# A change to a kernel

A Trainium2 kernel in raw Bass. Each change is traced through the code before it is run; then its result is given, and at the end why.

## The inputs

From the reference program:

~~~python
kernel_name = 'mk_decoder_postln_d1_seqx_r8_f72ed7'
~~~

The reference program's inputs, by name, type and shape:

~~~text
x: float32 [16, 64, 128]
ctx_1024: float32 [16, 64, 128]
L0_attn_W1: float32 [128, 384]
L0_attn_b1: float32 [384]
L0_attn_W2: float32 [128, 128]
L0_attn_b2: float32 [128]
L0_xattn_wq: float32 [128, 128]
L0_xattn_bq: float32 [128]
L0_xattn_wk: float32 [128, 128]
L0_xattn_bk: float32 [128]
L0_xattn_wv: float32 [128, 128]
L0_xattn_bv: float32 [128]
L0_xattn_wo: float32 [128, 128]
L0_xattn_bo: float32 [128]
L0_ffn_norm1_w: float32 [128]
L0_ffn_Wq: float32 [128, 128]
L0_ffn_Wk: float32 [128, 32]
L0_ffn_Wv: float32 [128, 32]
L0_ffn_Wo: float32 [128, 128]
L0_ffn_norm2_w: float32 [128]
L0_ffn_router_w: float32 [128, 8]
L0_ffn_router_b: float32 [8]
L0_ffn_W1: float32 [8, 128, 512]
L0_ffn_b1: float32 [8, 512]
L0_ffn_W2: float32 [8, 128, 512]
L0_ffn_b2: float32 [8, 512]
L0_ffn_W3: float32 [8, 512, 128]
L0_ffn_b3: float32 [8, 128]
~~~

## The kernel

This version passes the check below. Parts that the changes do not touch are left out, as marked.

~~~python
from contextlib import ExitStack
import numpy as np
import concourse.bass as bass
# ... lines 4 to 9 stand in the diff
P = 128
D = 128
S = 64
B = 16
NT = B * S // P
HD = 8
NP = 8
FF = 512
NE = 8
# ... lines 19 to 28 stand in the diff
        def sb(name, shape, dt=F32):
            return ctx.enter_context(nc.sbuf_tensor(name, shape, dt))
        def sem(name):
            return ctx.enter_context(nc.semaphore(name))
        bank = [ctx.enter_context(nc.psum_tensor(f"bank{i}", [P, 512], F32)) for i in range(8)]
        ps_score = [bank[0], bank[1]]
        ps_pt = [bank[2], bank[3]]
        ps_xt, ps_qkv, ps_o, ps_y = bank[4], bank[5], bank[6], bank[7]
        ps_v = ps_xt[:, 2 * P:3 * P]
        cst = sb("cst", [P, C_END])
        ident = cst[:, C_ID:C_ID + P]
        fold2 = cst[:, C_I2:C_I2 + S]
        mask_a = cst[:, C_MA:C_MA + 2]
        mask_p = cst[:, C_M8:C_M8 + NP]
# ... lines 43 to 55 stand in the diff
        w_q = sb("w_q", [P, 3, D])
        w_k = sb("w_k", [P, 3, D])
        w_v = sb("w_v", [P, 3, D])
# ... lines 59 to 66 left out
        q2 = sb("q2", [P, 3, 2, 2, S])
        kt = sb("kt", [P, 2, P])
        k2 = sb("k2", [P, 3, 2, NP, S])
        vbd = sb("vbd", [P, 4, 2, 4, 2, 17])
        s_sb = sb("s_sb", [P, 2, 512])
        p_sb = sb("p_sb", [P, 2, 512])
        pt_sb = sb("pt_sb", [P, 2, 512])
        smax = sb("smax", [P, 2, NP])
        rsum = sb("rsum", [P, 2, 2 * NP])
        o_sb = sb("o_sb", [P, 2, 2, NP, 2, HD])
        ot_sb = sb("ot_sb", [P, 2, P])
        res = sb("res", [P, 2, D])
        stats = sb("stats", [P, 2, 6])
        mv = sb("mv", [P, 2, 2])
        rstd = sb("rstd", [P, 2, 4])
        half_neg = sb("half_neg", [P, 1])
        rope_a = sb("rope_a", [P, D])
        rope_b = sb("rope_b", [P, D])
        sq = sb("sq", [P, D])
        w1 = sb("w1", [P, NE, FF])
        w2 = sb("w2", [P, NE, FF])
        w3 = sb("w3", [P, NE, 4, D])
        rw = sb("rw", [P, NE])
        rb = sb("rb", [P, NE])
        b_raw = sb("b_raw", [NE, 2 * FF + D])
# ... lines 92 to 114 stand in the diff
        in_ctx = sem("in_ctx")
        in_w = sem("in_w")
        in_wx = sem("in_wx")
        in_b = sem("in_b")
        in_w3rd = sem("in_w3rd")
        in_moe = sem("in_moe")
        in_brow = sem("in_brow")
        out_done = sem("out_done")
        c_base = sem("c_base")
# ... lines 124 to 126 left out
        c_zero = sem("c_zero")
        c_bqa = sem("c_bqa")
        c_rope = sem("c_rope")
# ... lines 130 to 135 stand in the diff
        pe_s = sem("pe_s")
        pe_pt = sem("pe_pt")
        pe_o = sem("pe_o")
# ... lines 139 to 153 left out
        d_res = sem("d_res")
        d_st = sem("d_st")
# ... lines 156 to 159 left out
        d_xm = sem("d_xm")
        g_k2 = sem("g_k2")
        g_rs = sem("g_rs")
# ... lines 163 to 182 stand in the diff
        def cnt_rs(n):
            return n + 1 if n < NT else (NT + 2 * (n - NT + 1) if n < 2 * NT else 3 * NT + (n - 2 * NT + 1))
        @block.sync
        def _(sp):
            tiles = "(t c) s e -> (c s) t e"
            sp.dma_start(x_tok[:, :, :], t_in["x"].rearrange(tiles, c=2)).then_inc(in_x, 16)
            sp.dma_start(w_raw[:, :], t_in["L0_attn_W1"]).then_inc(in_w, 16)
            sp.dma_start(w_o[:, 0, :], t_in["L0_attn_W2"]).then_inc(in_w, 16)
            b1 = t_in["L0_attn_b1"].rearrange("(h c d) -> c h d", c=3, d=HD)
            for c in range(3):
                sp.dma_start(bias_col[:, 0, c:c + 1], b1[c].rearrange("h (d u) -> h d u", u=1)).then_inc(in_b, 16)
            for c, n in enumerate(("bq", "bk", "bv")):
                sp.dma_start(bias_col[:, 1, c:c + 1],
                             t_in["L0_xattn_" + n].rearrange("(d u) -> d u", u=1)).then_inc(in_b, 16)
            sp.dma_start(c_tok[:, :, :], t_in["ctx_1024"].rearrange(tiles, c=2)).then_inc(in_ctx, 16)
            sp.dma_start(w1[:, :, :], t_in["L0_ffn_W1"].rearrange("e d f -> d e f")).then_inc(in_moe, 16)
            sp.dma_start(w2[:, :, :], t_in["L0_ffn_W2"].rearrange("e d f -> d e f")).then_inc(in_moe, 16)
            for e in range(NE):
                sp.dma_start(w3[:, e, :, :],
                             t_in["L0_ffn_W3"][e].rearrange("(c f) d -> f c d", f=P)).then_inc(in_moe, 16)
            sp.dma_start(rw[:, :], t_in["L0_ffn_router_w"]).then_inc(in_moe, 16)
            sp.dma_start(rb[:, :], t_in["L0_ffn_router_b"].rearrange("(a e) -> a e", a=1)
                         .to_broadcast([P, NE])).then_inc(in_moe, 16)
# ... lines 206 to 211 stand in the diff
            sp.wait_ge(out_done, 16 * NT)
        MOE_LOADS = 16 * (2 + NE + 2)
        @block.gpsimd
        def _(pool):
            g = nc.gpsimd
            g.memset(half_neg[:, :], -0.5).then_inc(c_half, 1)
# ... lines 218 to 223 left out
            pool.wait_ge(c_zero, 6)
            for s in range(3):
                for a in range(2):
                    g.tensor_tensor(bias_qa[:, s, a:a + 1], bias_col[:, s, 0:1], mask_a[:, a:a + 1],
                                    ALU.mult).then_inc(c_bqa, 1)
            def first_residual():
                pool.wait_ge(in_x, 16)
                pool.wait_ge(in_w3rd, 16 * 11)
                g.tensor_tensor(res_b[:, 0, :, :], x_tok[:, :, :],
                                bias_row[:, 0:1, :].to_broadcast([P, NT, D]), ALU.add).then_inc(c_resb, 1)
            def late_setup():
                g.tensor_tensor(rope_c[:, :], cst[:, C_COS:C_COS + D], w_norm[:, 0, :], ALU.mult).then_inc(c_rope, 1)
                g.tensor_tensor(rope_s[:, :], cst[:, C_SIN:C_SIN + D], w_norm[:, 0, :], ALU.mult).then_inc(c_rope, 1)
                for i, w in enumerate((w_k, w_v)):
                    g.tensor_copy(w[:, 2, :].rearrange("e (g r d) -> e g r d", r=4, d=HD),
                                  wkv_raw[:, i, :].rearrange("e (g u d) -> e g u d", u=1, d=HD)
# ... lines 240 to 252 stand in the diff
                    pool.wait_ge(pe_s, 2 * (n - 2))
                g.tensor_tensor(
                    k2[:, n % 3, :, :, :],
                    kt[:, n % 2, :].rearrange("c (b u k) -> c b u k", b=2, u=1).to_broadcast([P, 2, NP, S]),
                    mask_p.rearrange("c (v p u) -> c v p u", v=1, u=1).to_broadcast([P, 2, NP, S]),
                    ALU.mult).then_inc(g_k2, 1)
            links = [0]
            def link():
                links[0] += 1
                pool.wait_ge(g_rq, links[0])
            def row_scale(n):
                s, i = n // NT, n % 2
                r = rstd[:, i, :]
                if s < 2:
# ... lines 267 to 271 left out
                    g.tensor_scalar(r[:, 0:1], mv[:, i, 1:2], LN_EPS, None, ALU.add).then_inc(g_rq, 1)
                    link()
                    g.tensor_tensor(r[:, 1:2], r[:, 0:1], half_neg[:, :], ALU.pow).then_inc(g_rs, 1)
                    if s == 1:
                        pool.wait_ge(g_rs, cnt_rs(n) - 1)
                        g.tensor_tensor(r[:, 2:3], r[:, 1:2], r[:, 1:2], ALU.mult).then_inc(g_rq, 1)
                        link()
                        g.tensor_tensor(r[:, 2:3], r[:, 2:3], mv[:, i, 1:2], ALU.mult).then_inc(g_rq, 1)
                        link()
                        g.tensor_scalar(r[:, 2:3], r[:, 2:3], RMS_EPS, None, ALU.add).then_inc(g_rq, 1)
                        link()
                        g.tensor_tensor(r[:, 3:4], r[:, 2:3], half_neg[:, :], ALU.pow).then_inc(g_rs, 1)
                else:
                    pool.wait_ge(a_sq, n - 2 * NT + 1)
                    pool.wait_ge(d_ra, 2 * NT)
                    if n - 2 >= 2 * NT:
                        pool.wait_ge(d_xm, n - 2 - 2 * NT + 1)
                    g.tensor_scalar(r[:, 0:1], rstd_sum(n), 1.0 / D, RMS_EPS, ALU.mult, ALU.add).then_inc(g_rq, 1)
                    link()
                    g.tensor_tensor(r[:, 1:2], r[:, 0:1], half_neg[:, :], ALU.pow).then_inc(g_rs, 1)
            def add_bias(n):
# ... lines 293 to 298 stand in the diff
            for it in range(STEPS + 3):
                if it >= 3:
                    row_scale(it - 3)
                if it + 2 < STEPS:
                    expand_keys(it + 2)
                if it >= 4:
                    add_bias(it - 4)
                if it == 3:
                    late_setup()
# ... lines 308 to 318 stand in the diff
            def turn(o, i, idn):
                return mm(o, i, idn, start=True, stop=True, is_transpose=True)
            def turn_x(n):
# ... lines 322 to 332 left out
                src = (x_tok, x1, xr)[s]
                m = turn(ps_xt[:, 0:P], src[:, t, :], ident)
                if s == 1:
                    m = turn(ps_xt[:, P:2 * P], c_tok[:, t, :], ident)
                m.then_inc(pe_xt, 1)
            def project(n):
# ... lines 339 to 353 left out
                mm(ps_v, kv, w_v[:, s, :], start=True, stop=True).then_inc(pe_qkv, 1)
            def scores(n, b):
# ... lines 356 to 362 left out
                mm(ps_score[b][:, :], q2[:, i, b, :, :].rearrange("c a q -> c (a q)"),
                   k2[:, i, b, :, :].rearrange("c p k -> c (p k)"), start=False, stop=True).then_inc(pe_s, 1)
            def turn_p(n, b):
# ... lines 366 to 369 left out
                for j in range(4):
                    k = turn(ps_pt[b][:, j * P:(j + 1) * P], p_sb[:, b, j * P:(j + 1) * P], ident)
                k.then_inc(pe_pt, 1)
            def values(n, b):
# ... lines 374 to 379 left out
                for j in range(4):
                    c = b * 136 + j * 34
                    k = mm(ps_o[:, c:c + 34], pt_sb[:, b, j * P:(j + 1) * P],
                           vbd[:, i, b, j, :, :].rearrange("k p c -> k (p c)"), start=True, stop=True)
                k.then_inc(pe_o, 1)
            def turn_o(n):
                i = n % 2
                pe.wait_ge(d_o, 2 * (n + 1))
                if n >= 1:
                    pe.wait_ge(d_res, n)
                for b in range(2):
                    k = mm(ps_y[:, b * S:(b + 1) * S], o_sb[:, i, b, :, :, :].rearrange("q p a d -> q (p a d)"),
                           fold2, start=True, stop=True)
                k.then_inc(pe_ot, 1)
            def out_proj(n):
# ... lines 395 to 400 stand in the diff
            pe.wait_ge(in_wx, 64)
            for c in range(4):
                k = turn(ps_pt[0][:, c * P:(c + 1) * P], wx_raw[:, c, :], ident)
# ... lines 404 to 408 left out
            for it in range(STEPS + 2):
                if it < STEPS:
                    scores(it, 0)
                    scores(it, 1)
                if it + 2 < STEPS:
                    turn_x(it + 2)
                if 1 <= it <= STEPS:
                    turn_p(it - 1, 0)
                    turn_p(it - 1, 1)
                if it + 2 < STEPS:
                    project(it + 2)
                if 2 <= it:
                    turn_o(it - 2)
                if 1 <= it <= STEPS:
                    values(it - 1, 0)
# ... lines 424 to 475 stand in the diff
            act.dma_start(cst[:, :], consts).then_inc(in_cst, 16)
            for c, n in enumerate(("wq", "wk", "wv", "wo")):
                act.dma_start(wx_raw[:, c, :], t_in["L0_xattn_" + n]).then_inc(in_wx, 16)
            for r, n in ((bias_row[:, 0, :], "L0_attn_b2"), (bias_row[:, 1, :], "L0_xattn_bo"),
                         (w_norm[:, 0, :], "L0_ffn_norm1_w"), (w_norm[:, 1, :], "L0_ffn_norm2_w")):
                act.dma_start(r, t_in[n].rearrange("(a e) -> a e", a=1).to_broadcast([P, D])).then_inc(in_w3rd, 16)
# ... lines 482 to 485 left out
            act.dma_start(b_raw[:, 0:FF], t_in["L0_ffn_b1"]).then_inc(in_w3rd, 16)
            act.dma_start(b_raw[:, FF:2 * FF], t_in["L0_ffn_b2"]).then_inc(in_w3rd, 16)
            act.dma_start(b_raw[:, 2 * FF:], t_in["L0_ffn_b3"]).then_inc(in_w3rd, 16)
            def copy_xt(n):
# ... lines 490 to 493 left out
                A(xt[:, n % 2, 0:w, :].rearrange("c x t -> c (x t)"), ps_xt[:, 0:w * P], ACT.Copy).then_inc(a_xt, 1)
            def copy_qk(n):
# ... lines 496 to 503 left out
                A(kt[:, i, :], ps_qkv[:, P:2 * P], ACT.Identity, bias=bias_col[:, s, 1:2]).then_inc(a_k, 1)
# ... lines 505 to 507 left out
            def exponent(n, b):
# ... lines 509 to 512 left out
                A(p_sb[:, b, :], s_sb[:, b, :], ACT.Exp, scale=SCALE).then_inc(a_p, 1)
            def copy_pt(n, b):
# ... lines 515 to 518 left out
                A(pt_sb[:, b, :], ps_pt[b][:, :], ACT.Copy).then_inc(a_pt, 1)
            def copy_ot(n):
# ... lines 521 to 524 left out
                A(ot_sb[:, n % 2, :], ps_y[:, 0:P], ACT.Identity, bias=bias_col[:, s, 2:3]).then_inc(a_ot, 1)
            def square(n):
                t = n - 2 * NT
                act.wait_ge(d_res, n + 1)
# ... lines 529 to 532 left out
                A(sq[:, :], h3[:, t, :], ACT.Square, accum_out=mv[:, n % 2, 0:1]).then_inc(a_sq, 1)
# ... lines 534 to 537 left out
            for c, w in enumerate((w_q, w_k, w_v, w_o)):
                k = A(w[:, 1, :], ps_pt[0][:, c * P:(c + 1) * P], ACT.Copy)
# ... lines 540 to 542 left out
            for it in range(STEPS + 3):
                if it - 3 >= 2 * NT:
                    square(it - 3)
                if it + 2 < STEPS:
                    copy_xt(it + 2)
                if it < STEPS:
                    exponent(it, 0)
                if 1 <= it <= STEPS:
                    copy_pt(it - 1, 0)
                    copy_pt(it - 1, 1)
                if it < STEPS:
                    exponent(it, 1)
                if 2 <= it < STEPS + 2:
# ... lines 556 to 579 stand in the diff
            def row_max(n, b):
                m = 2 * n + b
                dve.wait_ge(pe_s, m + 1)
                if m >= 2:
                    dve.wait_ge(d_s, m - 1)
                v.tensor_reduce(smax[:, b, :], ps_score[b][:, :].rearrange("q (p k) -> q p k", k=S),
                                AX.X, ALU.max).then_inc(d_mx, 1)
            def minus_max(n, b):
# ... lines 588 to 591 left out
                v.tensor_tensor(s_sb[:, b, :].rearrange("q (p k) -> q p k", k=S),
                                ps_score[b][:, :].rearrange("q (p k) -> q p k", k=S),
                                smax[:, b, :].rearrange("q (p u) -> q p u", u=1).to_broadcast([P, NP, S]),
                                ALU.subtract).then_inc(d_s, 1)
            def copy_v(n):
                i = n % 4
                dve.wait_ge(pe_qkv, n + 1)
                if n == 0:
                    dve.wait_ge(c_zero, 6)
                if n >= 4:
                    dve.wait_ge(pe_o, 2 * (n - 3))
                for b in range(2):
                    for p2 in range(2):
                        v.tensor_copy(vbd[p2 * S:(p2 + 1) * S, i, b, :, p2, 0:16],
                                      ps_v[b * S:(b + 1) * S, :]
                                      .rearrange("k (j p c) -> k j p c", p=2, c=16)[:, :, p2, :]).then_inc(d_v, 1)
            def norm_o(n):
# ... lines 609 to 618 left out
                for a in range(2):
                    q = slice(a * S, (a + 1) * S)
                    v.tensor_tensor(o_sb[q, i, :, :, a, :], o[q, :, :, a * HD:(a + 1) * HD],
                                    rsum[q, i, :].rearrange("q (b p u) -> q b p u", b=2, u=1)
                                    .to_broadcast([S, 2, NP, HD]), ALU.mult).then_inc(d_o, 1)
            def add_res(n):
                s, t, i = n // NT, n % NT, n % 2
                dve.wait_ge(pe_y, n + 1)
                if s < 2:
# ... lines 628 to 630 left out
                    v.tensor_tensor(res[:, i, :], ps_y[:, P:2 * P], res_b[:, s, t, :], ALU.add).then_inc(d_res, 1)
                    dve.wait_ge(d_res, n + 1)
                    v.bn_stats(stats[:, i, :], res[:, i, :]).then_inc(d_st, 1)
                    dve.wait_ge(d_st, n + 1)
                    if n >= 2:
                        dve.wait_ge(g_rs, cnt_rs(n - 2))
                    v.bn_aggr(mv[:, i, :], stats[:, i, :]).then_inc(d_mv, 1)
                else:
                    dve.wait_ge(d_x, NT + t + 1)
                    v.tensor_tensor(h3[:, t, :], ps_y[:, P:2 * P], x2[:, t, :], ALU.add).then_inc(d_res, 1)
            def finish(n):
                s, t, i = n // NT, n % NT, n % 2
                dve.wait_ge(g_rs, cnt_rs(n))
                if s < 2:
                    v.tensor_scalar((x1, x2)[s][:, t, :], res[:, i, :], mv[:, i, 0:1], rstd[:, i, 1:2],
                                    ALU.subtract, ALU.mult).then_inc(d_x, 1)
                if s == 1:
# ... lines 648 to 652 left out
                    for r, w in ((rope_a, rope_c), (rope_b, rope_s)):
                        v.scalar_tensor_tensor(r[:, :], x2[:, t, :], rstd[:, i, 3:4], w[:, :],
                                               ALU.mult, ALU.mult).then_inc(d_ra, 1)
# ... lines 656 to 659 left out
                    v.tensor_tensor(xr[:, t, 0:half], ra[:, :, 0], rbb[:, :, 1], ALU.subtract).then_inc(d_xr, 1)
                    v.tensor_tensor(xr[:, t, half:D], rbb[:, :, 0], ra[:, :, 1], ALU.add).then_inc(d_xr, 1)
                if s == 2:
                    v.scalar_tensor_tensor(xm[:, t, :], h3[:, t, :], rstd[:, i, 1:2], w_norm[:, 1, :],
                                           ALU.mult, ALU.mult).then_inc(d_xm, 1)
            v.memset(vbd[:, :, :, :, :, :], 0.0).then_inc(c_zero, 1)
            v.memset(o_sb[:, :, :, :, :, :], 0.0).then_inc(c_zero, 1)
            dve.wait_ge(c_zero, 2)
            v.memset(vbd[0:S, :, :, :, 0, 16:17], 1.0).then_inc(c_zero, 1)
# ... lines 669 to 677 stand in the diff
                if 2 <= it < STEPS + 2:
                    norm_o(it - 2)
                if it >= 3:
                    add_res(it - 3)
                if it < STEPS:
# ... lines 683 to 686 left out
                if it + 2 < STEPS:
# ... lines 688 to 690 left out
            chain = [0]
            def link(ins):
# ... lines 693 to 699 stand in the diff
                return ap.rearrange("q (t u) -> q t u", u=1).to_broadcast(full)
            dve.wait_ge(in_moe, MOE_LOADS)
# ... lines 702 to 711 stand in the diff
                link(v.tensor_tensor(rt[:, 1, :, :], rt[:, 0, :, :], order, ALU.mult))
                link(v.tensor_reduce(rv[:, 7, :], rt[:, 1, :, :], AX.X, ALU.max))
                link(v.tensor_tensor(one_hot, rt[:, 1, :, :], bc(rv[:, 7, :]), ALU.is_equal))
            pick(lg, rv[:, 0, :], rt[:, 2, :, :])
            link(v.scalar_tensor_tensor(rt[:, 3, :, :], rt[:, 2, :, :], -3.0e38, lg, ALU.mult, ALU.add))
# ... lines 717 to 758 stand in the diff
    c[:, C_ID:C_ID + P] = np.eye(P)
    c[r, C_I2 + r % S] = 1
    q, k = r[:, None] % S, np.arange(512)[None, :] % S
    c[:, C_MASK:C_MASK + 512] = np.where(k <= q, 0.0, -1e30)
    half = P // 2
    theta = (np.float32(1.0) / np.float32(10000.0) ** (np.arange(half, dtype=np.float32) / np.float32(half)))
    ang = (r % S).astype(np.float32)[:, None] * theta[None, :].astype(np.float32)
    c[:, C_COS:C_COS + P] = np.repeat(np.cos(ang), 2, axis=1)
# ... lines 767 to 772 stand in the diff
    from concourse.bass_utils import run_bass_kernel_spmd
    nc = bacc.Bacc("TRN2", target_bir_lowering=False, num_devices=1)
    arrays, t_in = {}, {}
    for name, a in inputs.items():
        a = np.ascontiguousarray(a)
        arrays["in_" + name] = a
        t_in[name] = nc.dram_tensor("in_" + name, a.shape, mybir.dt.from_np(a.dtype), kind="ExternalInput").ap()
    arrays["in_consts"] = _consts()
    consts = nc.dram_tensor("in_consts", (P, C_END), F32, kind="ExternalInput").ap()
    out = nc.dram_tensor("out", (B, S, D), F32, kind="ExternalOutput").ap()
# ... lines 783 to 785 left out
~~~

## The check

Each version is built for the chip and then run in the instruction-level simulator with its race detector on. The run must end, and the outputs must be finite and agree with the reference within bounds. A version can fail by a data race, a semaphore race, a deadlock, NaN or inf, wrong values, a read of memory that it has not written, or a refusal by the build. The simulator fills memory that was never written with NaN and refuses most reads of bytes that still belong to an earlier tile.

## Change 1, to the kernel above

~~~diff
--- before.py
+++ after.py
@@ -4,6 +4,7 @@
 from concourse import mybir
 F32 = mybir.dt.float32
 BF16 = mybir.dt.bfloat16
+I32 = mybir.dt.int32
 ALU = mybir.AluOpType
 ACT = mybir.ActivationFunctionType
 AX = mybir.AxisListType
@@ -19,10 +20,27 @@
 SCALE = float(HD) ** -0.5
 STAGES = 3
 STEPS = STAGES * NT
-RT_EXP = 13
+RT_EXP = 12
 LN_EPS = 1e-5
 RMS_EPS = 1e-6
-C_ID, C_I2, C_MASK, C_COS, C_SIN, C_MA, C_M8, C_END = 0, 128, 192, 704, 832, 960, 962, 970
+NG = 26
+NJ = 24
+C_ID = 0
+C_I2 = C_ID + P
+C_MASK = C_I2 + S
+C_COS = C_MASK + 512
+C_SIN = C_COS + D
+C_MA = C_SIN + D
+C_M8 = C_MA + 2
+C_IOTA = C_M8 + NP
+C_TRI = C_IOTA + P
+C_J = C_TRI + P
+C_K = C_J + NG
+C_LT = C_K + NE
+C_P = C_LT + NE * NE
+C_T = C_P + 1
+C_ORD = C_T + 2 * NT
+C_END = C_ORD + NE
 def decoder_kernel(nc, t_in, consts, out):
     ctx = ExitStack()
     with ctx:
@@ -43,13 +61,13 @@
         ident_bf = sb("ident_bf", [P, P], BF16)
         mask_bf = sb("mask_bf", [P, 512], BF16)
         ones_bf = sb("ones_bf", [3, P], BF16)
-        x_tok = sb("x_tok", [P, NT, D])
-        c_tok = sb("c_tok", [P, NT, D])
+        early = sb("early", [P, 4, NT, D])
+        x_tok, c_tok, res_b = early[:, 0], early[:, 1], early[:, 2:4]
+        xg = early[:, :].rearrange("q a t e -> q (a t) e")
         x1 = sb("x1", [P, NT, D])
         x2 = sb("x2", [P, NT, D])
         xr = sb("xr", [P, NT, D])
         h3 = sb("h3", [P, NT, D])
-        res_b = sb("res_b", [P, 2, NT, D])
         w_raw = sb("w_raw", [P, 3 * D])
         wx_raw = sb("wx_raw", [P, 4, D])
         wkv_raw = sb("wkv_raw", [P, 2, 32])
@@ -92,23 +110,44 @@
         b_hi = sb("b_hi", [NE, 2 * FF + D], BF16)
         b_mid = sb("b_mid", [NE, 2 * FF + D], BF16)
         b_lo = sb("b_lo", [NE, 2 * FF + D], BF16)
-        b_r1 = sb("b_r1", [NE, 2 * FF + D])
-        b_r2 = sb("b_r2", [NE, 2 * FF + D])
         b_row = sb("b_row", [3, NE, 2 * FF + D], BF16)
         xm = sb("xm", [P, NT, D])
         xmt = sb("xmt", [P, NT, D])
         logit = sb("logit", [P, NT, NE])
         rt = sb("rt", [P, 8, NT, NE])
         rv = sb("rv", [P, 8, NT])
-        comb = sb("comb", [P, NT, NE])
-        silu = sb("silu", [P, 2, FF])
-        hh = sb("hh", [P, 2, FF])
-        ht = sb("ht", [P, 2, FF])
-        acc = sb("acc", [P, NT, D])
+        sel = sb("sel", [P, NT, NE], BF16)
+        tri_bf = sb("tri_bf", [P, P], BF16)
+        iota_bf = sb("iota_bf", [P, P], BF16)
+        all1_bf = sb("all1_bf", [P, P], BF16)
+        over = sb("over", [P, NE, NE])
+        n_tiles = sb("n_tiles", [P, NE])
+        first = sb("first", [P, NE])
+        ex_f = sb("ex_f", [1, NJ, NE])
+        ex_n = sb("ex_n", [1, NJ])
+        ex_i = sb("ex_i", [1, NJ], I32)
+        last_i = sb("last_i", [1, 2], I32)
+        dest = sb("dest", [P, NT, NE])
+        slot_f = sb("slot_f", [P, 2, NT])
+        slot_i = sb("slot_i", [P, 2, NT], I32)
+        part_i = sb("part_i", [P, 2, 2 * NT], I32)
+        part_f = sb("part_f", [P, 2, 2 * NT])
+        lo_hot = sb("lo_hot", [P, 2 * NT, P], BF16)
+        hi_hot = sb("hi_hot", [P, 2 * NT, NG])
+        hi_p = sb("hi_p", [P, 2 * NT, NG], BF16)
+        hi_t = sb("hi_t", [P, 2 * NT, NG], BF16)
+        tok_i = sb("tok_i", [P, NG], I32)
+        xs = sb("xs", [P, 2, P])
+        xgt = sb("xgt", [P, 2, P])
+        silu, hh, ht = s_sb, p_sb, pt_sb
+        eo = sb("eo", [P, NJ, D])
+        yg = k2[:, :, :, :, :].rearrange("q s b p k -> q (s b p k)")[:, 0:2 * NT * D].rearrange(
+            "q (c e) -> q c e", e=D)
+        acc = xr
         fstats = sb("fstats", [P, NT, 6])
         fmv = sb("fmv", [P, NT, 2])
         frstd = sb("frstd", [P, NT, 2])
-        base = sb("base", [P, NT, D])
+        base = x2
         y_out = x1
         in_cst = sem("in_cst")
         in_x = sem("in_x")
@@ -130,6 +169,7 @@
         c_resb = sem("c_resb")
         c_bparts = sem("c_bparts")
         c_half = sem("c_half")
+        c_hot = sem("c_hot")
         pe_wx = sem("pe_wx")
         pe_xt = sem("pe_xt")
         pe_qkv = sem("pe_qkv")
@@ -163,20 +203,38 @@
         g_rq = sem("g_rq")
         d_fmv = sem("d_fmv")
         g_frs = sem("g_frs")
-        pe_xmt = sem("pe_xmt")
-        a_xmt = sem("a_xmt")
+        d_ord = sem("d_ord")
+        pe_rt_turn = sem("pe_rt_turn")
+        a_rt_copy = sem("a_rt_copy")
         pe_lg = sem("pe_lg")
         d_lg = sem("d_lg")
         d_rt = sem("d_rt")
         a_rt = sem("a_rt")
+        pe_rank = sem("pe_rank")
+        pe_tok = sem("pe_tok")
+        d_sel = sem("d_sel")
+        d_ex = sem("d_ex")
+        d_xs = sem("d_xs")
+        d_hot = sem("d_hot")
+        d_tok = sem("d_tok")
+        xm_out = sem("xm_out")
+        y_zero = sem("y_zero")
+        y_out_s = sem("y_out_s")
+        g_gather = sem("g_gather")
+        g_yg = [sem(f"g_yg{t}") for t in range(NT)]
+        pe_xgt = sem("pe_xgt")
+        a_xgt = sem("a_xgt")
         pe_h = sem("pe_h")
         a_silu = sem("a_silu")
         d_hh = sem("d_hh")
         pe_ht = sem("pe_ht")
         a_ht = sem("a_ht")
         pe_e = sem("pe_e")
+        d_eo = sem("d_eo")
         d_acc = sem("d_acc")
         d_fin = sem("d_fin")
+        xm_d = nc.dram_tensor("xm_scratch", (NT * P, D), F32, kind="Internal").ap()
+        y_d = nc.dram_tensor("y_scratch", (NJ * P, D), F32, kind="Internal").ap()
         block = ctx.enter_context(nc.Block())
         def rstd_sum(n):
             return mv[:, n % 2, 0:1]
@@ -206,6 +264,18 @@
             sp.wait_ge(c_bparts, 5)
             for k, part in enumerate((b_hi, b_mid, b_lo)):
                 sp.dma_start(b_row[k:k + 1, :, :], part[:, :]).then_inc(in_brow, 16)
+            sp.wait_ge(c_zero, 7)
+            sp.dma_start(y_d.rearrange("(a q) e -> q a e", q=P), eo[:, :, :]).then_inc(y_zero, 16)
+            for t in range(NT):
+                sp.wait_ge(d_xm, t + 1)
+                sp.dma_start(xm_d[t * P:(t + 1) * P, :], xm[:, t, :]).then_inc(xm_out, 16)
+            sp.wait_ge(y_zero, 16)
+            sp.wait_ge(d_ex, 1)
+            last = sp.value_load(last_i[0:1, 0:1], min_val=NT - 1, max_val=NJ // 2 - 1)
+            with sp.Fori(0, last + 1) as i:
+                sp.wait_ge(d_eo, 2 * i + 2)
+                sp.dma_start(y_d.rearrange("(a q) e -> q a e", q=P)[:, bass.ds(i * 2, 2), :],
+                             eo[:, bass.ds(i * 2, 2), :]).then_inc(y_out_s, 16)
             for t in range(NT):
                 sp.wait_ge(d_fin, t + 1)
                 sp.dma_start(out.rearrange(tiles, c=2)[:, t, :], y_out[:, t, :]).then_inc(out_done, 16)
@@ -240,13 +310,13 @@
                                   .to_broadcast([P, 4, 4, HD])).then_inc(c_wq, 1)
                 g.tensor_copy(b_hi[:, :], b_raw[:, :]).then_inc(c_bparts, 1)
                 pool.wait_ge(c_bparts, 1)
-                g.tensor_tensor(b_r1[:, :], b_raw[:, :], b_hi[:, :], ALU.subtract).then_inc(c_bparts, 1)
+                g.tensor_tensor(b_raw[:, :], b_raw[:, :], b_hi[:, :], ALU.subtract).then_inc(c_bparts, 1)
                 pool.wait_ge(c_bparts, 2)
-                g.tensor_copy(b_mid[:, :], b_r1[:, :]).then_inc(c_bparts, 1)
+                g.tensor_copy(b_mid[:, :], b_raw[:, :]).then_inc(c_bparts, 1)
                 pool.wait_ge(c_bparts, 3)
-                g.tensor_tensor(b_r2[:, :], b_r1[:, :], b_mid[:, :], ALU.subtract).then_inc(c_bparts, 1)
+                g.tensor_tensor(b_raw[:, :], b_raw[:, :], b_mid[:, :], ALU.subtract).then_inc(c_bparts, 1)
                 pool.wait_ge(c_bparts, 4)
-                g.tensor_copy(b_lo[:, :], b_r2[:, :]).then_inc(c_bparts, 1)
+                g.tensor_copy(b_lo[:, :], b_raw[:, :]).then_inc(c_bparts, 1)
             def expand_keys(n):
                 pool.wait_ge(a_k, n + 1)
                 if n >= 3:
@@ -293,6 +363,11 @@
                 if n < NT:
                     pool.wait_ge(d_x, n + 1)
                     g.tensor_tensor(res_b[:, 1, n, :], x1[:, n, :], bias_row[:, 1, :], ALU.add).then_inc(c_resb, 1)
+            def last_scale(t):
+                pool.wait_ge(d_fmv, t + 1)
+                g.tensor_scalar(frstd[:, t, 0:1], fmv[:, t, 1:2], LN_EPS, None, ALU.add).then_inc(g_frs, 1)
+                pool.wait_ge(g_frs, 2 * t + 1)
+                g.tensor_tensor(frstd[:, t, 1:2], frstd[:, t, 0:1], half_neg[:, :], ALU.pow).then_inc(g_frs, 1)
             expand_keys(0)
             expand_keys(1)
             first_residual()
@@ -308,11 +383,23 @@
             for t in range(NT):
                 pool.wait_ge(d_res, 2 * NT + t + 1)
                 g.tensor_tensor(base[:, t, :], h3[:, t, :], x2[:, t, :], ALU.add).then_inc(c_base, 1)
+            pool.wait_ge(xm_out, 16 * NT)
+            pool.wait_ge(d_tok, 1)
+            for j in range(NG):
+                pool.indirect_dma_start(xg[:, j, :], None, xm_d[:, :],
+                                        bass.IndirectOffsetOnAxis(ap=tok_i[:, j:j + 1], axis=0)).then_inc(g_gather, 16)
+                if j % 2 == 1:
+                    pool.wait_ge(g_gather, 16 * (j + 1))
+            last = pool.value_load(last_i[0:1, 0:1], min_val=NT - 1, max_val=NJ // 2 - 1)
+            pool.wait_ge(y_out_s, last * 16 + 16)
             for t in range(NT):
-                pool.wait_ge(d_fmv, t + 1)
-                g.tensor_scalar(frstd[:, t, 0:1], fmv[:, t, 1:2], LN_EPS, None, ALU.add).then_inc(g_frs, 1)
-                pool.wait_ge(g_frs, 2 * t + 1)
-                g.tensor_tensor(frstd[:, t, 1:2], frstd[:, t, 0:1], half_neg[:, :], ALU.pow).then_inc(g_frs, 1)
+                for k in range(2):
+                    pool.indirect_dma_start(yg[:, 2 * t + k, :], None, y_d[:, :],
+                                            bass.IndirectOffsetOnAxis(ap=slot_i[:, k, t:t + 1], axis=0)).then_inc(g_yg[t], 16)
+                if t >= 2:
+                    last_scale(t - 2)
+            last_scale(NT - 2)
+            last_scale(NT - 1)
         @block.tensor
         def _(pe):
             mm = nc.tensor.matmul
@@ -395,6 +482,17 @@
                 s, i = n // NT, n % 2
                 pe.wait_ge(a_ot, n + 1)
                 mm(ps_y[:, P:2 * P], ot_sb[:, i, :], w_o[:, s, :], start=True, stop=True).then_inc(pe_y, 1)
+            def route_turn(h):
+                for t in range(4 * h, 4 * h + 4):
+                    pe.wait_ge(d_xm, t + 1)
+                    k = turn(ps_pt[h][:, (t % 4) * P:(t % 4 + 1) * P], xm[:, t, :], ident)
+                k.then_inc(pe_rt_turn, 1)
+            def route_logits(h):
+                pe.wait_ge(a_rt_copy, h + 1)
+                pe.wait_ge(in_moe, MOE_LOADS)
+                for t in range(4 * h, 4 * h + 4):
+                    k = mm(ps_qkv[:, t * NE:(t + 1) * NE], xmt[:, t, :], rw[:, :], start=True, stop=True)
+                k.then_inc(pe_lg, 1)
             pe.wait_ge(in_cst, 16)
             turn_x(0)
             project(0)
@@ -424,52 +522,96 @@
                     values(it - 1, 1)
                 if 2 <= it:
                     out_proj(it - 2)
+                if it == STEPS:
+                    route_turn(0)
+            route_turn(1)
+            route_logits(0)
+            route_logits(1)
+            ps_rank, ps_count, ps_tok = bank[6][:, 0:NT * NE], bank[6][:, NT * NE:NT * NE + NE], bank[7][:, 0:NG]
+            pe.wait_ge(d_sel, 1)
+            pe.wait_ge(c_hot, 3)
+            mm(ps_rank, tri_bf[:, :], sel[:, :, :].rearrange("q t e -> q (t e)"), start=True, stop=False)
+            for t in range(NT - 1):
+                u = NT - 1 - t
+                mm(bank[6][:, (t + 1) * NE:NT * NE], all1_bf[:, :],
+                   sel[:, t:t + 1, :].to_broadcast([P, u, NE]), start=False, stop=(t == NT - 2))
             for t in range(NT):
-                pe.wait_ge(d_xm, t + 1)
-                if t >= 1:
-                    pe.wait_ge(a_xmt, t)
-                turn(ps_xt[:, 0:P], xm[:, t, :], ident).then_inc(pe_xmt, 1)
-                pe.wait_ge(a_xmt, t + 1)
-                if t == 0:
-                    pe.wait_ge(in_moe, MOE_LOADS)
-                mm(ps_qkv[:, t * NE:(t + 1) * NE], xmt[:, t, :], rw[:, :], start=True, stop=True).then_inc(pe_lg, 1)
+                k = mm(ps_count, all1_bf[:, :], sel[:, t, :], start=(t == 0), stop=(t == NT - 1))
+            k.then_inc(pe_rank, 1)
+            pe.wait_ge(d_hot, 2)
+            for c in range(2 * NT):
+                pe.wait_ge(d_hot, 3 + c)
+                mm(ps_tok, lo_hot[:, c, :], hi_p[:, c, :], start=(c == 0), stop=False)
+                k = mm(ps_tok, lo_hot[:, c, :], hi_t[:, c, :], start=False, stop=(c == 2 * NT - 1))
+            k.then_inc(pe_tok, 1)
             ps_h1, ps_h2 = [bank[0], bank[2]], [bank[1], bank[3]]
-            ps_ht, ps_e = bank[4], [bank[5], bank[6]]
-            def up(i):
-                t, e = i // NE, i % NE
-                if i >= 2:
-                    pe.wait_ge(d_hh, i - 1)
+            ps_ht, ps_e, ps_xgt = bank[4], [bank[5], bank[6]], bank[7]
+            def turn_slots():
+                for u in range(2):
+                    k = turn(ps_xgt[:, u * P:(u + 1) * P], xs[:, u, :], ident)
+                k.then_inc(pe_xgt, 1)
+            def expert(j):
+                return pe.value_load(ex_i[0:1, bass.ds(j, 1)], min_val=0, max_val=NE - 1)
+            def up(u, e):
                 for dst, w, c in ((ps_h1, w1, 0), (ps_h2, w2, FF)):
-                    mm(dst[i % 2][:, :], ones_bf[:, :], b_row[:, e, c:c + FF], start=True, stop=False)
-                    k = mm(dst[i % 2][:, :], xmt[:, t, :], w[:, e, :], start=False, stop=True)
+                    mm(dst[u][:, :], xgt[:, u, :], w[:, bass.ds(e, 1), :].rearrange("d a f -> d (a f)"),
+                       start=True, stop=False)
+                    k = mm(dst[u][:, :], ones_bf[:, :],
+                           b_row[:, bass.ds(e, 1), c:c + FF].rearrange("d a f -> d (a f)"), start=False, stop=True)
                 k.then_inc(pe_h, 1)
-            def turn_h(i):
-                pe.wait_ge(d_hh, i + 1)
-                if i >= 1:
-                    pe.wait_ge(a_ht, i)
+            def turn_h(u):
                 for c in range(4):
-                    k = turn(ps_ht[:, c * P:(c + 1) * P], hh[:, i % 2, c * P:(c + 1) * P], ident)
+                    k = turn(ps_ht[:, c * P:(c + 1) * P], hh[:, u, c * P:(c + 1) * P], ident)
                 k.then_inc(pe_ht, 1)
-            def down(i):
-                e = i % NE
-                pe.wait_ge(a_ht, i + 1)
-                if i >= 2:
-                    pe.wait_ge(d_acc, i - 1)
-                dst = ps_e[i % 2][:, 0:D]
-                mm(dst, ones_bf[:, :], b_row[:, e, 2 * FF:2 * FF + D], start=True, stop=False)
+            def down(u, e):
+                dst = ps_e[u][:, 0:D]
                 for c in range(4):
-                    k = mm(dst, ht[:, i % 2, c * P:(c + 1) * P], w3[:, e, c, :], start=False, stop=(c == 3))
-                k.then_inc(pe_e, 1)
+                    mm(dst, ht[:, u, c * P:(c + 1) * P], w3[:, bass.ds(e, 1), c, :].rearrange("d a f -> d (a f)"),
+                       start=(c == 0), stop=False)
+                mm(dst, ones_bf[:, :], b_row[:, bass.ds(e, 1), 2 * FF:2 * FF + D].rearrange("d a f -> d (a f)"),
+                   start=False, stop=True).then_inc(pe_e, 1)
             pe.wait_ge(in_brow, 48)
-            pe.wait_ge(d_lg, 1)
-            N = NT * NE
-            for i in range(N + 2):
-                if i < N:
-                    up(i)
-                if 1 <= i <= N:
-                    turn_h(i - 1)
-                if i >= 2:
-                    down(i - 2)
+            pe.wait_ge(in_moe, MOE_LOADS)
+            pe.wait_ge(d_ex, 1)
+            pe.wait_ge(d_tok, 1)
+            ea, eb = expert(0), expert(1)
+            pe.wait_ge(d_xs, 1)
+            turn_slots()
+            pe.wait_ge(a_xgt, 1)
+            up(0, ea)
+            up(1, eb)
+            pe.wait_ge(d_hh, 1)
+            turn_h(0)
+            pe.wait_ge(d_xs, 2)
+            turn_slots()
+            pe.wait_ge(a_ht, 1)
+            down(0, ea)
+            last = pe.value_load(last_i[0:1, 0:1], min_val=NT - 1, max_val=NJ // 2 - 1)
+            with pe.Fori(0, last) as i:
+                ea, eb, before = expert(2 * i + 2), expert(2 * i + 3), expert(2 * i + 1)
+                pe.wait_ge(a_xgt, i + 2)
+                pe.wait_ge(d_hh, 2 * i + 1)
+                up(0, ea)
+                pe.wait_ge(d_hh, 2 * i + 2)
+                pe.wait_ge(a_ht, 2 * i + 1)
+                turn_h(1)
+                up(1, eb)
+                pe.wait_ge(d_hh, 2 * i + 3)
+                pe.wait_ge(a_ht, 2 * i + 2)
+                turn_h(0)
+                pe.wait_ge(d_xs, i + 3)
+                turn_slots()
+                pe.wait_ge(d_eo, 2 * i + 1)
+                down(1, before)
+                pe.wait_ge(a_ht, 2 * i + 3)
+                down(0, ea)
+            e_last = expert(2 * last + 1)
+            pe.wait_ge(d_hh, 2 * last + 2)
+            pe.wait_ge(a_ht, 2 * last + 1)
+            turn_h(1)
+            pe.wait_ge(a_ht, 2 * last + 2)
+            pe.wait_ge(d_eo, 2 * last)
+            down(1, e_last)
         @block.scalar
         def _(act):
             A = nc.scalar.activation
@@ -556,24 +698,45 @@
                     copy_ot(it - 2)
                 if it + 2 < STEPS:
                     copy_qk(it + 2)
-            act.wait_ge(d_res, STEPS)
-            for t in range(NT):
-                act.wait_ge(pe_xmt, t + 1)
-                A(xmt[:, t, :], ps_xt[:, 0:P], ACT.Copy).then_inc(a_xmt, 1)
+            for h in range(2):
+                act.wait_ge(pe_rt_turn, h + 1)
+                A(xmt[:, 4 * h:4 * h + 4, :].rearrange("c t q -> c (t q)"), ps_pt[h][:, :], ACT.Copy).then_inc(a_rt_copy, 1)
             act.wait_ge(d_rt, RT_EXP)
             A(rv[:, 3, :], rv[:, 2, :], ACT.Exp).then_inc(a_rt, 1)
-            N = NT * NE
-            for i in range(N + 1):
-                if i < N:
-                    act.wait_ge(pe_h, i + 1)
-                    if i >= 2:
-                        act.wait_ge(d_hh, i - 1)
-                    A(silu[:, i % 2, :], (bank[0], bank[2])[i % 2][:, :], ACT.Silu).then_inc(a_silu, 1)
-                if i >= 1:
-                    act.wait_ge(pe_ht, i)
-                    if i >= 3:
-                        act.wait_ge(pe_e, i - 2)
-                    A(ht[:, (i - 1) % 2, :], bank[4][:, :], ACT.Copy).then_inc(a_ht, 1)
+            ps_h1 = [bank[0], bank[2]]
+            def copy_slots():
+                A(xgt[:, :, :].rearrange("c u q -> c (u q)"), bank[7][:, 0:2 * P], ACT.Copy).then_inc(a_xgt, 1)
+            def gate(u):
+                A(silu[:, u, :], ps_h1[u][:, :], ACT.Silu).then_inc(a_silu, 1)
+            def copy_ht(u):
+                A(ht[:, u, :], bank[4][:, :], ACT.Copy).then_inc(a_ht, 1)
+            act.wait_ge(pe_xgt, 1)
+            copy_slots()
+            for u in range(2):
+                act.wait_ge(pe_h, u + 1)
+                gate(u)
+            act.wait_ge(pe_ht, 1)
+            copy_ht(0)
+            act.wait_ge(pe_xgt, 2)
+            copy_slots()
+            act.wait_ge(d_ex, 1)
+            last = act.value_load(last_i[0:1, 0:1], min_val=NT - 1, max_val=NJ // 2 - 1)
+            with act.Fori(0, last) as i:
+                act.wait_ge(pe_h, 2 * i + 3)
+                act.wait_ge(d_hh, 2 * i + 1)
+                gate(0)
+                act.wait_ge(pe_ht, 2 * i + 2)
+                act.wait_ge(d_eo, 2 * i + 1)
+                copy_ht(1)
+                act.wait_ge(pe_h, 2 * i + 4)
+                act.wait_ge(d_hh, 2 * i + 2)
+                gate(1)
+                act.wait_ge(pe_ht, 2 * i + 3)
+                copy_ht(0)
+                act.wait_ge(pe_xgt, i + 3)
+                copy_slots()
+            act.wait_ge(pe_ht, 2 * last + 2)
+            copy_ht(1)
         @block.vector
         def _(dve):
             v = nc.vector
@@ -669,9 +832,13 @@
             v.memset(vbd[S:P, :, :, :, 1, 16:17], 1.0).then_inc(c_zero, 1)
             v.memset(ones_bf[:, :], 1.0).then_inc(c_zero, 1)
             v.memset(bias_col[:, 2, :], 0.0).then_inc(c_zero, 1)
+            v.memset(eo[:, :, :], 0.0).then_inc(c_zero, 1)
+            v.memset(all1_bf[:, :], 1.0).then_inc(c_hot, 1)
             dve.wait_ge(in_cst, 16)
             v.tensor_copy(ident_bf[:, :], ident).then_inc(c_bf, 1)
             v.tensor_copy(mask_bf[:, :], cst[:, C_MASK:C_MASK + 512]).then_inc(c_bf, 1)
+            v.tensor_copy(tri_bf[:, :], cst[:, C_TRI:C_TRI + P]).then_inc(c_hot, 1)
+            v.tensor_copy(iota_bf[:, :], cst[:, C_IOTA:C_IOTA + P]).then_inc(c_hot, 1)
             copy_v(0)
             copy_v(1)
             for it in range(STEPS + 3):
@@ -693,7 +860,7 @@
                 chain[0] += 1
                 ins.then_inc(d_rt, 1)
                 dve.wait_ge(d_rt, chain[0])
-            dve.wait_ge(pe_lg, NT)
+            dve.wait_ge(pe_lg, 2)
             full = [P, NT, NE]
             lg = logit[:, :, :]
             def bc(ap):
@@ -702,10 +869,7 @@
             v.tensor_tensor(lg, ps_qkv[:, 0:NT * NE].rearrange("q (t e) -> q t e", e=NE), rb[:, :].rearrange("q (u e) -> q u e", u=1).to_broadcast(full),
                             ALU.add).then_inc(d_lg, 1)
             dve.wait_ge(d_lg, 1)
-            order = rt[:, 7, :, :]
-            for e in range(NE):
-                k = v.memset(rt[:, 7, :, e:e + 1], float(NE - e))
-            link(k)
+            order = cst[:, C_ORD:C_ORD + NE].rearrange("q (u e) -> q u e", u=1).to_broadcast(full)
             def pick(src, vmax, one_hot):
                 link(v.tensor_reduce(vmax, src, AX.X, ALU.max))
                 link(v.tensor_tensor(rt[:, 0, :, :], src, bc(vmax), ALU.is_equal))
@@ -717,42 +881,113 @@
             pick(rt[:, 3, :, :], rv[:, 1, :], rt[:, 4, :, :])
             link(v.tensor_tensor(rv[:, 2, :], rv[:, 1, :], rv[:, 0, :], ALU.subtract))
             assert chain[0] == RT_EXP, chain
+            v.tensor_tensor(sel[:, :, :], rt[:, 2, :, :], rt[:, 4, :, :], ALU.add).then_inc(d_sel, 1)
             dve.wait_ge(a_rt, 1)
             link(v.tensor_scalar(rv[:, 4, :], rv[:, 3, :], 1.0, None, ALU.add))
             link(v.reciprocal(rv[:, 5, :], rv[:, 4, :]))
             link(v.tensor_tensor(rv[:, 6, :], rv[:, 3, :], rv[:, 5, :], ALU.mult))
-            link(v.tensor_tensor(rt[:, 5, :, :], rt[:, 2, :, :], bc(rv[:, 5, :]), ALU.mult))
-            link(v.tensor_tensor(rt[:, 6, :, :], rt[:, 4, :, :], bc(rv[:, 6, :]), ALU.mult))
-            link(v.tensor_tensor(comb[:, :, :], rt[:, 5, :, :], rt[:, 6, :, :], ALU.add))
-            N = NT * NE
-            for i in range(N + 2):
-                if i < N:
-                    dve.wait_ge(a_silu, i + 1)
-                    if i >= 2:
-                        dve.wait_ge(pe_ht, i - 1)
-                    v.tensor_tensor(hh[:, i % 2, :], (bank[1], bank[3])[i % 2][:, :], silu[:, i % 2, :],
-                                    ALU.mult).then_inc(d_hh, 1)
-                if i >= 2:
-                    j = i - 2
-                    t, e = j // NE, j % NE
-                    dve.wait_ge(pe_e, j + 1)
-                    if j >= 1:
-                        dve.wait_ge(d_acc, j)
-                    src = base if e == 0 else acc
-                    if e == 0:
-                        dve.wait_ge(c_base, t + 1)
-                    v.scalar_tensor_tensor(acc[:, t, :], (bank[5], bank[6])[j % 2][:, 0:D], comb[:, t, e:e + 1],
-                                           src[:, t, :], ALU.mult, ALU.add).then_inc(d_acc, 1)
-            dve.wait_ge(d_acc, N)
-            for t in range(NT):
-                v.bn_stats(fstats[:, t, :], acc[:, t, :]).then_inc(d_st, 1)
-            for t in range(NT):
-                dve.wait_ge(d_st, 2 * NT + t + 1)
-                v.bn_aggr(fmv[:, t, :], fstats[:, t, :]).then_inc(d_fmv, 1)
-            for t in range(NT):
+            dve.wait_ge(pe_rank, 1)
+            sq8 = [P, NE, NE]
+            def rows(c, n):
+                return cst[:, c:c + n].rearrange("q (u e) -> q u e", u=1)
+            link(v.tensor_tensor(over[:, :, :],
+                                 bank[6][:, NT * NE:NT * NE + NE].rearrange("q (e u) -> q e u", u=1).to_broadcast(sq8),
+                                 rows(C_K, NE).to_broadcast(sq8), ALU.is_gt))
+            link(v.tensor_reduce(n_tiles[:, :], over[:, :, :], AX.X, ALU.add))
+            link(v.tensor_tensor(over[:, :, :], rows(C_LT, NE * NE).rearrange("q u (e f) -> q (u e) f", f=NE),
+                                 n_tiles[:, :].rearrange("q (u e) -> q u e", u=1).to_broadcast(sq8), ALU.mult))
+            link(v.tensor_reduce(first[:, :], over[:, :, :], AX.X, ALU.add))
+            link(v.scalar_tensor_tensor(dest[:, :, :], first[:, :].rearrange("q (u e) -> q u e", u=1).to_broadcast(full),
+                                        float(P), bank[6][:, 0:NT * NE].rearrange("q (t e) -> q t e", e=NE),
+                                        ALU.mult, ALU.add))
+            for k in range(2):
+                link(v.tensor_tensor(rt[:, k, :, :], rt[:, 2 + 2 * k, :, :], dest[:, :, :], ALU.mult))
+                link(v.tensor_reduce(slot_f[:, k, :], rt[:, k, :, :], AX.X, ALU.add))
+            sf = slot_f[:, :, :].rearrange("q k t -> q (k t)")
+            si = slot_i[:, :, :].rearrange("q k t -> q (k t)")
+            link(v.tensor_copy(si, sf))
+            link(v.tensor_scalar(part_i[:, 0, :], si, P - 1, None, ALU.bitwise_and))
+            link(v.tensor_scalar(part_i[:, 1, :], si, 7, None, ALU.logical_shift_right))
+            link(v.tensor_copy(part_f[:, :, :], part_i[:, :, :]))
+            hot = [P, 2 * NT, NG]
+            link(v.tensor_tensor(hi_hot[:, :, :], rows(C_J, NG).to_broadcast(hot),
+                                 part_f[:, 1, :].rearrange("q (c u) -> q c u", u=1).to_broadcast(hot), ALU.is_equal))
+            v.tensor_scalar(hi_p[:, :, :], hi_hot[:, :, :], cst[:, C_P:C_P + 1], None, ALU.mult).then_inc(d_hot, 1)
+            v.tensor_tensor(hi_t[:, :, :], hi_hot[:, :, :],
+                            cst[:, C_T:C_T + 2 * NT].rearrange("q (c u) -> q c u", u=1).to_broadcast(hot),
+                            ALU.mult).then_inc(d_hot, 1)
+            dve.wait_ge(c_hot, 3)
+            for c in range(2 * NT):
+                v.tensor_scalar(lo_hot[:, c, :], iota_bf[:, :], part_f[:, 0, c:c + 1], None,
+                                ALU.is_equal).then_inc(d_hot, 1)
+            ex = [1, NJ, NE]
+            link(v.tensor_tensor(ex_f[:, :, :], first[0:1, :].rearrange("q (u e) -> q u e", u=1).to_broadcast(ex),
+                                 cst[0:1, C_J:C_J + NJ].rearrange("q (j u) -> q j u", u=1).to_broadcast(ex), ALU.is_le))
+            link(v.tensor_reduce(ex_n[:, :], ex_f[:, :, :], AX.X, ALU.add))
+            link(v.tensor_scalar(ex_i[:, :], ex_n[:, :], -1.0, None, ALU.add))
+            link(v.scalar_tensor_tensor(last_i[:, 1:2], first[0:1, NE - 1:NE], -1.0, n_tiles[0:1, NE - 1:NE],
+                                        ALU.add, ALU.add))
+            v.tensor_scalar(last_i[:, 0:1], last_i[:, 1:2], 1, None, ALU.logical_shift_right).then_inc(d_ex, 1)
+            dve.wait_ge(pe_tok, 1)
+            v.tensor_copy(tok_i[:, :], bank[7][:, 0:NG]).then_inc(d_tok, 1)
+            ps_h2, ps_e = [bank[1], bank[3]], [bank[5], bank[6]]
+            def take_slots(j):
+                v.tensor_scalar(xs[:, :, :], xg[:, bass.ds(j, 2), :], 0.0, None, ALU.add).then_inc(d_xs, 1)
+            def hidden(u):
+                v.tensor_tensor(hh[:, u, :], ps_h2[u][:, :], silu[:, u, :], ALU.mult).then_inc(d_hh, 1)
+            def keep_out(u, j):
+                v.tensor_scalar(eo[:, bass.ds(j, 1), :].rearrange("q a e -> q (a e)"), ps_e[u][:, 0:D],
+                                0.0, None, ALU.add).then_inc(d_eo, 1)
+            dve.wait_ge(g_gather, 32)
+            take_slots(0)
+            for u in range(2):
+                dve.wait_ge(a_silu, u + 1)
+                hidden(u)
+            dve.wait_ge(g_gather, 64)
+            dve.wait_ge(pe_xgt, 1)
+            take_slots(2)
+            dve.wait_ge(pe_e, 1)
+            dve.wait_ge(y_zero, 16)
+            keep_out(0, 0)
+            dve.wait_ge(d_ex, 1)
+            last = dve.value_load(last_i[0:1, 0:1], min_val=NT - 1, max_val=NJ // 2 - 1)
+            with dve.Fori(0, last) as i:
+                dve.wait_ge(a_silu, 2 * i + 3)
+                dve.wait_ge(pe_ht, 2 * i + 1)
+                hidden(0)
+                dve.wait_ge(a_silu, 2 * i + 4)
+                dve.wait_ge(pe_ht, 2 * i + 2)
+                hidden(1)
+                dve.wait_ge(g_gather, 32 * i + 66)
+                dve.wait_ge(pe_xgt, i + 2)
+                take_slots(2 * i + 4)
+                dve.wait_ge(pe_e, 2 * i + 2)
+                keep_out(1, 2 * i + 1)
+                dve.wait_ge(pe_e, 2 * i + 3)
+                keep_out(0, 2 * i + 2)
+            dve.wait_ge(pe_e, 2 * last + 2)
+            keep_out(1, 2 * last + 1)
+            fin = [2 * NT]
+            def step(ins):
+                fin[0] += 1
+                ins.then_inc(d_st, 1)
+                dve.wait_ge(d_st, fin[0])
+            def normalise(t):
                 dve.wait_ge(g_frs, 2 * (t + 1))
                 v.tensor_scalar(y_out[:, t, :], acc[:, t, :], fmv[:, t, 0:1], frstd[:, t, 1:2],
                                 ALU.subtract, ALU.mult).then_inc(d_fin, 1)
+            dve.wait_ge(c_base, NT)
+            for t in range(NT):
+                dve.wait_ge(g_yg[t], 32)
+                step(v.scalar_tensor_tensor(acc[:, t, :], yg[:, 2 * t, :], rv[:, 5, t:t + 1], base[:, t, :],
+                                            ALU.mult, ALU.add))
+                step(v.scalar_tensor_tensor(acc[:, t, :], yg[:, 2 * t + 1, :], rv[:, 6, t:t + 1], acc[:, t, :],
+                                            ALU.mult, ALU.add))
+                step(v.bn_stats(fstats[:, t, :], acc[:, t, :]))
+                v.bn_aggr(fmv[:, t, :], fstats[:, t, :]).then_inc(d_fmv, 1)
+                if t >= 1:
+                    normalise(t - 1)
+            normalise(NT - 1)
 def _consts():
     c = np.zeros((P, C_END), np.float32)
     r = np.arange(P)
@@ -767,6 +1002,15 @@
     c[:, C_SIN:C_SIN + P] = np.repeat(np.sin(ang), 2, axis=1)
     c[r, C_MA + (r // HD) % 2] = 1
     c[r, C_M8 + r // (2 * HD)] = 1
+    c[:, C_IOTA:C_IOTA + P] = r
+    c[:, C_TRI:C_TRI + P] = r[:, None] < r[None, :]
+    c[:, C_J:C_J + NG] = np.arange(NG)
+    c[:, C_K:C_K + NE] = P * np.arange(NE)
+    e = np.arange(NE)
+    c[:, C_LT:C_LT + NE * NE] = (e[None, :] < e[:, None]).ravel()
+    c[:, C_P] = r
+    c[:, C_T:C_T + 2 * NT] = P * (np.arange(2 * NT) % NT)
+    c[:, C_ORD:C_ORD + NE] = NE - e
     return c
 def kernel(**inputs):
     import concourse.bacc as bacc
~~~

### Trace

1. The diff, in order.
- Constants: `RT_EXP` becomes 12; NG = 26, NJ = 24; new columns of `cst`.
- Buffers: `early` carries `x_tok`, `c_tok`, `res_b` and `xg`; `yg` lies over `k2`, `acc` over `xr`, `base` over `x2`, and `silu`/`hh`/`ht` over `s_sb`/`p_sb`/`pt_sb`.
- Semaphores: `d_xs`, `g_gather`, `g_yg[t]`, `d_eo`, `y_out_s` and others; DRAM scratch `xm_d`, `y_d`.
- sync: zero `y_d`, store `xm`, a loop storing `eo` in pairs.
- gpsimd: residual split in place in `b_raw`; 26 row gathers; 16 gathers from `y_d`.
- tensor: `route_turn`, logits, ranks in bank 6, the token list in bank 7, a loop over experts.
- scalar: matching copies and Silu, with a loop.
- vector: routing arithmetic, slots, a loop with `take_slots`, final combine.
- `_consts`: the new columns filled.

2. Constants. One `pick` links reduce, is_equal, mult, reduce, is_equal: 5. Two picks, the `scalar_tensor_tensor` and the subtract give 5 + 1 + 5 + 1 = 12, which equals `RT_EXP`; the removed memset link explains the drop from 13. Closed.

3. Sizes. There are 2 × 1024 = 2048 assignments, so 16 full tiles and at most 7 more, 23 in all; NJ = 24 covers them. `last_i` is (total − 1) >> 1, from 15 >> 1 = 7 = NT − 1 to 22 >> 1 = 11 = NJ // 2 − 1, as the `value_load` bounds say. With last = 11 the loop runs i = 0..10, the greatest expert index is 2·10 + 3 = 23, and `take_slots(2 * i + 4)` reaches 24 and 25, inside NG = 26. `xg` has 4 × 8 = 32 rows. Closed.

4. Does `xg` overwrite live `x_tok` or `res_b`? The gathers wait `d_tok`, 1, which vector increments after `pe_tok`; that follows the whole layer loop on tensor, and vector's `add_res` reads come before `d_tok` on its own chain. The pool's own reads of `x_tok` and `x1` feed `c_resb`, which those residuals use. Closed.

5. Is `y_d` or `eo` raced? sync waits `c_zero`, 7 (the seventh memset is `eo`) and stores zeros; vector waits `y_zero`, 16 before `keep_out(0, 0)`, and sync waits it before its stores. In the sync loop i = 0 waits `d_eo` 2, i = 11 waits 24; vector yields 1 + 2·last + 1 = 24 at last = 11. The pool waits `last * 16 + 16` = 192, all 12 stores, before reading `y_d`. Only the full total can meet that. Closed.

6. PSUM. `route_turn(0)` writes bank 2 after `values(23, ·)`, whose input `pt_sb` had to be copied out of that bank. In bank 6 the rank group ends before `ps_count` starts; clearing the written-bits then leaves the finished rank data alone, as the Trainium skill's PSUM page states (bits are cleared, not data). `hi_p` and `hi_t` accumulate into one group in bank 7; `turn_slots` waits `d_tok` before reusing that bank. Closed.

7. Tensor loop, i = 0: `up(0)` after `d_hh` 1 and `a_xgt` 2; `turn_h(1)` after `a_ht` 1 (bank 4 free); `up(1)` overwrites banks 2 and 3 after `d_hh` 2. `down(1)` waits `d_eo` 1. Scalar's `copy_ht(1)` waits `pe_ht` 2, `copy_slots` waits `pe_xgt` 3. Vector produces `d_xs` 3 in trip 0, and tensor waits `i + 3` = 3. At i = 10 tensor waits `d_xs` 13; vector makes 2 + 11 = 13. No cycle appears.

8. The gather count. The pool issues, for j = 0..25, an `indirect_dma_start` into `xg[:, j, :]` with `.then_inc(g_gather, 16)`, and after odd j waits `16 * (j + 1)`. So j = 0 and 1 are in flight together and end at 32; 2 and 3 end at 64; 4 and 5 at 96; 24 and 25 at 416. Vector reads two rows per call. `take_slots(0)` waits 32 and `take_slots(2)` waits 64: both exact pair totals, met only when both gathers are done.

9. In the loop: `dve.wait_ge(g_gather, 32 * i + 66)` before `take_slots(2 * i + 4)`. Trip 0 reads rows 4 and 5, whose pair ends at 96, but the wait asks 66. Trip 5 reads rows 14 and 15, pair total 256; the wait asks 226, above the prior total 224. Trip 10 reads rows 24 and 25, total 416; the wait asks 386, above 384. Each trip's threshold is two above the previous pair's total and 30 below its own.

10. Does anything else order those gathers with the read? The pool's wait for 96 comes after j = 5 but gives vector no signal; vector's other waits in the trip are `a_silu`, `pe_ht` and `pe_xgt`, none set by the pool. `y_zero` and `d_ex` are older. So only the `g_gather` wait can cover it.

11. What meets 66? After the pool's wait the value is 64 with j = 4 and j = 5 both outstanding. Either one's completion takes it to 80, which is above 66; on hardware a few +1s from either do. The Trainium skill's DMA page says that two DMAs through the same engine are not ordered and that intermediate values do not tell which bytes have landed; it warns expressly about two DMAs in flight sharing a semaphore. So the wait can be met by j = 4's increments or by j = 5's, with the other row unlanded. Every trip has this ambiguity, independent of timing luck; the unordered read of `xg` follows from it.

12. Remaining places. `g_yg[t]` has its own semaphore per t and is waited at 32, both gathers. `fin` starts at 2·NT = 16, the count left by `add_res`, and each t adds three waited steps. `last_scale(t - 2)` needs only `d_fmv` for an earlier t, whose gathers are issued already. The in-place subtracts on `b_raw` are separated by `c_bparts` waits. These close.

13. Weighing: the one fault is the loop's `g_gather` threshold. It is a wait that increments of two unordered DMAs can meet, found at the wait itself; the data race on `xg[:, 5, :]` is its consequence at the following instruction. A semaphore race is expected to be reported first, with a data race as the close alternative.

Verdict before the run: it fails with a semaphore race (chance of passing: 4 in 100).

### Result

The version failed with a semaphore race.

~~~text
SemaphoreRace: DVE (I-4030) waits for semaphore $171 g_gather >= 66, which can be met by Pool (I-494) (incremented it to 80) and also by Pool (I-494) (incremented it to 80), Pool (I-497) (incremented it to 96), Pool (I-501) (incremented it to 112), Pool (I-504) (incremented it to 128), Pool (I-508) (incremented it to 144), Pool (I-511) (incremented it to 160), Pool (I-515) (incremented it to 176), Pool (I-518) (incremented it to 192), Pool (I-522) (incremented it to 208), Pool (I-525) (incremented it to 224), Pool (I-529) (incremented it to 240), Pool (I-532) (incremented it to 256), Pool (I-539) (incremented it to 288): on hardware the wait may pass after either.
~~~

## Trying a fix

Steps 9 and 11 found this: DVE's wait for `g_gather` >= 66 is trip 0's `32 * i + 66`. Pool's I-494 raises 64 to 80, already enough, while 96 needs both gathers. The repair must ask for each pair's full total, `32 * i + 96`.

~~~diff
--- before.py
+++ after.py
@@ -959,5 +959,5 @@
                 dve.wait_ge(pe_ht, 2 * i + 2)
                 hidden(1)
-                dve.wait_ge(g_gather, 32 * i + 66)
+                dve.wait_ge(g_gather, 32 * i + 96)
                 dve.wait_ge(pe_xgt, i + 2)
                 take_slots(2 * i + 4)
~~~

Trip i now waits for the total of rows 2i + 4 and 2i + 5. The pool issues the next pair only after that same total, so later increments cannot stand in for missing ones. Trip 10 asks 416, exactly what 26 gathers give, so no deadlock arises. Other shared DMA counts, `y_out_s`, `xm_out` and `g_yg[t]`, are awaited in full. The remaining risk is a second fault hidden behind the first, perhaps in the final combine. Chance of passing: 93 in 100.

The patched version passed the check.

The run confirms that the pair total closes the race and that no second fault of the kinds checked lay behind it; the patched version was not run on a chip. The patch cures the fault and adds no more order than `take_slots` needs, because it reads both rows. It gives up no part of the change, and the next pair's gathers may still run beside it. The printed lines show no other place to mend.

## Why change 1 failed

The rule is that a wait must not be met by different sets of unordered increments. It comes from the message and from the Trainium skill's DMA page: two DMAs in flight are unordered, and an intermediate value does not say which bytes landed. Nothing protected these lines before the change, which brought in the gathers and the wait together. A chip would be harmed too: `take_slots` could read a row not yet landed, and the DMA page reports stale data from this pattern on trn2. The kernel itself on a chip: not run.

The trace in hindsight. The forecast before the first run was right. Steps 8, 9 and 11 decided it: pair totals 96, 256 and 416 against thresholds 66, 226 and 386, each 30 short.

Step 10 is false in "vector's other waits in the trip are `a_silu`, `pe_ht` and `pe_xgt`": the trip also waits `pe_e` twice, both after `take_slots`, so the finding stands. Step 12 is false in "needs only `d_fmv`": `last_scale` also waits `g_frs` at 2t + 1, which the pool's own increment meets.

Steps 4 and 6 rest partly on left-out lines: the `c_resb` waits and the waits of `values`. The failing run settled the `g_gather` doubt alone; the patched version's pass bears out the other closings as far as the check reaches. The data race named as a consequence was not reported; with the 96 threshold its cause is gone.

To carry over. When two gathers in flight share a semaphore, compute the count at which every row read has landed, and check that the consumer's threshold is exactly that total, or a later pair's full total, rather than a little above the previous one. Check also that every increment the total does not count is ordered after the wait or after the counted increments; here the pool's wait after each pair gives that order.
